# A change to a kernel

A Trainium2 kernel in raw Bass. Each change is traced through the code before it is run; then its result is given, and at the end why.

## The inputs

The reference program's inputs, by name, type and shape:

~~~text
x: float32 [16, 56, 128]
ctx_1024: float32 [16, 1500, 128]
mask_1x1xSxS2_ff0: float32 [1, 1, 56, 1500]
L0_attn_Wq: float32 [128, 128]
L0_attn_bq: float32 [128]
L0_attn_Wk: float32 [128, 128]
L0_attn_bk: float32 [128]
L0_attn_Wv: float32 [128, 128]
L0_attn_bv: float32 [128]
L0_attn_Wo: float32 [128, 128]
L0_attn_bo: float32 [128]
L0_attn_slopes: float32 [16]
L0_xattn_Wq: float32 [128, 128]
L0_xattn_bq: float32 [128]
L0_xattn_Wk: float32 [128, 128]
L0_xattn_bk: float32 [128]
L0_xattn_Wv: float32 [128, 128]
L0_xattn_bv: float32 [128]
L0_xattn_Wo: float32 [128, 128]
L0_xattn_bo: float32 [128]
L0_ffn_shared_w1: float32 [512, 128]
L0_ffn_shared_b1: float32 [512]
L0_ffn_shared_w2: float32 [128, 512]
L0_ffn_shared_b2: float32 [128]
L0_ffn_router_w: float32 [8, 128]
L0_ffn_router_b: float32 [8]
L0_ffn_spec_w1: float32 [8, 512, 128]
L0_ffn_spec_b1: float32 [8, 512]
L0_ffn_spec_w2: float32 [8, 128, 512]
L0_ffn_spec_b2: float32 [8, 128]
~~~

## The kernel

This version passes the check below. Parts that the changes do not touch are left out, as marked.

~~~python
from contextlib import ExitStack
import numpy as np
import concourse.bass as bass
from concourse import mybir
ALU = mybir.AluOpType
# ... lines 6 to 11 stand in the diff
B = 16
S = 56
TOK = B * S
NT = TOK // P
HALF = TOK // 2
H = 16
DH = P // H
PAIRS = H // 2
PQ = 2 * S
SK = 1500
KW = 125
KT = SK // KW
KC = 500
NKC = SK // KC
SKP = SK + 4
VC = DH + 1
VW = H * VC + 24
# ... lines 29 to 33 left out
SCALE = float(DH) ** -0.5
K_PART = (0, 1, 0, 1, 2, 0)
Q_PART = (0, 0, 1, 1, 0, 2)
ROWS = 16 * len(K_PART)
# ... lines 38 to 40 left out
    part = np.arange(P)
    eye = np.eye(P, dtype=np.float32)
# ... lines 43 to 52 left out
        tile, block = (h // 3, h % 3) if h < 12 else (h - 12, 3)
# ... lines 54 to 71 left out
BQ1, BK1, BV1, BQ2, BK2, BV2 = range(6)
ROW_BO1, ROW_BO2, ROW_RB, ROW_SL = 0, P, 2 * P, 2 * P + E
NROW = 2 * P + E + H
WQ1, WK1, WV1, WO1, WQ2, WK2, WV2, WO2 = range(8)
W1_AT, W2_AT, B1_AT = 0, F, 2 * F
NW = 2 * F + FC
def build(nc, x, x_t, ctx_t, mask, w_t, bias_cols, rows, router_t, experts, b2, constants, out):
    with ExitStack() as top:
        def sem(name):
            return top.enter_context(nc.semaphore(name))
        def tensors(stack):
            return lambda name, shape, dt=F32: stack.enter_context(nc.sbuf_tensor(name, shape, dt))
        sb = tensors(top)
        ps = top.enter_context(nc.psum_tensor("ps", [P, 8, 512], F32))
        const = sb("const", [P, NCONST])
        wts = sb("wts", [P, 8, P])
        bias = sb("bias", [P, 6])
        row = sb("row", [P, NROW])
        xn = sb("xn", [P, NT, P])
        xt = sb("xt", [P, TOK])
        att = sb("att", [P, TOK])
# ... lines 93 to 96 left out
        eye = c("eye")
        sel = c("sel").rearrange("p (k j m) -> p k j m", k=2, j=4)
        consts_in = sem("consts_in")
# ... lines 100 to 106 stand in the diff
        def self_attention():
            with ExitStack() as st:
                sa = tensors(st)
# ... lines 110 to 114 left out
                k_heads = [sa(f"k_heads_{u}", [P, 2, H, S]) for u in range(2)]
                sc = [sa(f"sc1_{u}", [P, H, S]) for u in range(2)]
                p_t = [sa(f"p_t_{u}", [PQ, PAIRS, P]) for u in range(2)]
# ... lines 118 to 124 stand in the diff
                alibi_ready = sem("alibi_ready")
                ones_ready = sem("ones_ready1")
# ... lines 127 to 129 left out
                v_ready = sem("v_ready1")
                scores_done = sem("scores_done1")
# ... lines 132 to 139 left out
                normed = sem("normed1")
                o_turned = sem("o_turned1")
                att_ready = sem("att_ready1")
# ... lines 143 to 155 left out
                def later(j, n):
                    return not isinstance(j, int) or j >= n
                with nc.Block() as block:
                    @block.sync
                    def _(sp):
                        sp.dma_start(xt[:, :], x_t).then_inc(x_in, 16)
                        sp.dma_start(wts[:, :, :], w_t).then_inc(x_in, 16)
                        sp.dma_start(bias[:, :], bias_cols).then_inc(x_in, 16)
# ... lines 164 to 169 stand in the diff
                    def _(pool):
# ... lines 171 to 176 stand in the diff
                            if later(j, 2):
                                pool.wait_ge(scores_done, j - 1)
# ... lines 179 to 186 left out
                            for b in range(2):
                                ks = k[:, bass.ds(j * PQ + b * S, S)]
                                nc.gpsimd.tensor_tensor(k_heads[u][:, b], ks.unsqueeze(1).to_broadcast([P, H, S]),
                                                        c("head").unsqueeze(2).to_broadcast([P, H, S]),
                                                        ALU.mult).then_inc(heads_ready, 1)
# ... lines 192 to 197 stand in the diff
                        for n, w in enumerate((WQ1, WK1)):
                            for a in range(2):
                                nc.tensor.matmul(ps[:, 2 * n + a, 0:HALF], wts[:, w, :],
                                                 xt[:, a * HALF:(a + 1) * HALF],
                                                 start=True, stop=True).then_inc(projected, 1)
# ... lines 203 to 209 stand in the diff
                            for b in range(2):
                                last = nc.tensor.matmul(ps[0:PQ, 6, b * P:(b + 1) * P],
# ... lines 212 to 217 stand in the diff
                            for a in range(2):
                                for b in range(2):
                                    last = nc.tensor.matmul(
                                        ps[64 * b:64 * b + 64, 2 * u + a, 0:HALF], q_now[u][:, b, :],
# ... lines 222 to 228 stand in the diff
                            for p in range(PAIRS):
                                last = nc.tensor.transpose(
# ... lines 231 to 240 stand in the diff
                                        ps[64 * b:64 * b + 64, 7, 2 * VC * p:2 * VC * (p + 1)],
                                        p_t[u][:, p, 64 * b:64 * b + 64],
# ... lines 243 to 250 stand in the diff
                        def exp(j, u):
                            act.wait_ge(shifted, j + 1)
                            nc.scalar.activation(sc[u][:, :, :], sc[u][:, :, :], ACT.Exp).then_inc(exp_done, 1)
                        def copy(j, u):
                            act.wait_ge(turned, j + 1)
                            if later(j, 2):
# ... lines 257 to 266 stand in the diff
                                exp(j, u)
# ... lines 268 to 275 stand in the diff
                                                    bias[:, BQ1:BQ1 + 1], SCALE, ALU.add, ALU.mult)\
                                     .then_inc(qk_ready, 1)
                        for a in range(2):
# ... lines 279 to 284 stand in the diff
                        own = c("own").rearrange("p (h d) -> p h d", d=DH)
                        for u in range(2):
                            for b in range(2):
                                nc.vector.tensor_copy(v_own[u][:, b, :, DH:VC], own[0:PQ, :, 0:1])\
# ... lines 289 to 304 stand in the diff
                            nc.vector.tensor_tensor(
                                sc[u][:, :, :].rearrange("p (a h) s -> p a (h s)", a=2),
                                ps[:, 2 * u:2 * u + 2, 0:HALF],
# ... lines 308 to 310 left out
                            nc.vector.tensor_reduce(row_max[u][:, :], sc[u][:, :, :], AX.X, ALU.max)\
                                     .then_inc(max_ready, 1)
                            dve.wait_ge(max_ready, j + 1)
                            nc.vector.tensor_tensor(sc[u][:, :, :], sc[u][:, :, :],
# ... lines 315 to 329 stand in the diff
                                ps[:, 7, 256:384].rearrange("p (b s) -> p b s", b=2)[:, :, 0:S],
                                bias[:, BV1:BV1 + 1], None, ALU.add).then_inc(att_ready, 1)
                        sweep(front, back)(dve)
        def normalise(dve, act_done, named, y, target):
            stats, mv, rstd = named["stats"], named["mv"], named["rstd"]
            for t in range(NT):
# ... lines 336 to 343 left out
            for t in range(NT):
                nc.vector.tensor_scalar(target[:, t, :], y[:, t, :], mv[:, t, 0:1], rstd[:, t:t + 1],
                                        ALU.subtract, ALU.mult).then_inc(named["normal_ready"], 1)
# ... lines 347 to 350 left out
        def norm_names(tag, sx):
            named = {n: sem(f"{n}_{tag}") for n in
# ... lines 353 to 358 left out
        def project_and_norm(tag, w, bo_at):
            with ExitStack() as st:
# ... lines 361 to 367 left out
                with nc.Block() as block:
                    @block.gpsimd
                    def _(pool):
                        nc.gpsimd.tensor_tensor(xn[:, :, :], xn[:, :, :],
                                                row[:, bo_at:bo_at + P].unsqueeze(1).to_broadcast([P, NT, P]),
                                                ALU.add).then_inc(with_bias, 1)
                    @block.tensor
                    def _(pe):
                        for t in range(NT):
                            last = nc.tensor.matmul(ps[:, t // 4, (t % 4) * P:(t % 4 + 1) * P],
                                                    att[:, t * P:(t + 1) * P], wts[:, w, :],
                                                    start=True, stop=True)
                            if t in (3, NT - 1):
                                last.then_inc(product, 1)
                        for t in range(NT):
                            pe.wait_ge(named["normal_ready"], t + 1)
                            last = nc.tensor.transpose(ps[:, 2 + t // 4, (t % 4) * P:(t % 4 + 1) * P],
                                                       xn[:, t, :], eye)
                            if t in (3, NT - 1):
                                last.then_inc(turned, 1)
                    @block.scalar
                    def _(act):
                        deviation(act, named)
                        for n, (a, z) in enumerate(((0, 4), (4, NT))):
                            act.wait_ge(turned, n + 1)
                            nc.scalar.copy(xt[:, a * P:z * P], ps[:, 2 + n, 0:(z - a) * P]).then_inc(xt_ready, 1)
                    @block.vector
                    def _(dve):
                        dve.wait_ge(with_bias, 1)
                        for n, (a, z) in enumerate(((0, 4), (4, NT))):
                            dve.wait_ge(product, n + 1)
# ... lines 399 to 429 stand in the diff
                    values[u][0:KW, 4 * n:4 * n + 4, 0:H * VC].rearrange("p t (h e) -> p t h e", e=VC)[:, :, :, 0:DH],
                    ps[0:KW, bank, :].rearrange("p (t h d) -> p t h d", t=4, d=DH))
            def k_split(dve, u, n, bank, count, names):
                hi_ready, rest_ready, mid_ready, bank_read, parts_ready = names
                cols = slice(n * KC, (n + 1) * KC)
                nc.vector.tensor_scalar(k_part[u][:, 0, cols], ps[:, bank, 0:KC], bias[:, BK2:BK2 + 1], None,
                                        ALU.add).then_inc(hi_ready, 1)
                dve.wait_ge(hi_ready, count + 1)
                nc.vector.scalar_tensor_tensor(out=k_rest[:, :], in0=ps[:, bank, 0:KC],
                                               scalar=bias[:, BK2:BK2 + 1], in1=k_part[u][:, 0, cols],
                                               op0=ALU.add, op1=ALU.subtract).then_inc(rest_ready, 1)
                dve.wait_ge(rest_ready, count + 1)
                nc.vector.tensor_copy(k_part[u][:, 1, cols], k_rest[:, :]).then_inc(mid_ready, 1)
                dve.wait_ge(mid_ready, count + 1)
# ... lines 444 to 533 stand in the diff
                bank_read = sem("proj_bank_free")
                k_hi = sem("k_hi_ready")
# ... lines 536 to 538 left out
                v_ready = sem("values_ready")
# ... lines 540 to 545 left out
                scores_done = sem("scores_done2")
# ... lines 547 to 554 left out
                att_ready = sem("att_ready2")
# ... lines 556 to 563 left out
                with nc.Block() as block:
                    @block.sync
                    def _(sp):
                        def kstack(u):
# ... lines 568 to 587 stand in the diff
                                sp.wait_ge(scores_done, batch_scored)
                                kstack(u)
                        batches(sp, body)
                    @block.gpsimd
                    def _(pool):
                        def take(b, u):
# ... lines 594 to 604 stand in the diff
                            for p in range(PAIRS):
# ... lines 606 to 609 left out
                            last.then_inc(scores_done, 1)
# ... lines 611 to 622 left out
                        def unit(kind, u, n, m, bank):
                            pe.wait_ge(bank_read, m + 1)
                            last = (k_matmul if kind == "k" else v_matmul)(pe, u, n, bank)
# ... lines 626 to 632 stand in the diff
                            unit("v", 0, n, 6 + n, 6 + n % 2)
# ... lines 634 to 641 left out
                        def body(b, u, i, load, k_next, v_next):
                            for t in range(KT):
                                if t == 0:
                                    pe.wait_ge(v_ready, 3 * b + 3)
                                    pe.wait_ge(out_free, b + 1)
                                pe.wait_ge(exp_done, KT * b + t + 1)
# ... lines 648 to 658 left out
                                if v_next and t == 4:
                                    pe.wait_ge(out_free, b + 2)
                                    pe.wait_ge(terms_ready, b + 2)
                                    nc.tensor.matmul(ps[:, 5 - u, 256:256 + H], ones[:, :], terms[:, :],
# ... lines 663 to 669 stand in the diff
                        for kind in range(2):
# ... lines 671 to 678 left out
                    def _(act):
                        def body(b, u, i, load, k_next, v_next):
                            for t in range(KT):
                                if t == 0:
                                    act.wait_ge(shift_ready, b + 1)
                                act.wait_ge(scores_done, KT * b + t + 1)
                                act.wait_ge(probs_free, KT * b + t + 1)
                                s = 2 * (t % 2)
                                nc.scalar.activation(probs[t % 3][:, :, :], ps[:, s:s + 2, 0:HALF], ACT.Exp,
                                                     bias=shift[u][:, 0:1]).then_inc(exp_done, 1)
                        batches(act, body)
# ... lines 690 to 771 left out
            with nc.Block() as block:
                @block.vector
                def _(dve):
                    nc.vector.tensor_scalar(bad[:, 0:1], worst[:, :], GUARD, None, ALU.is_le).then_inc(bad_ready, 1)
                    nc.vector.tensor_scalar(bad[:, 1:2], mask_max[:, :], 0.0, None, ALU.is_equal)\
                             .then_inc(bad_ready, 1)
                    dve.wait_ge(counted, 1)
                    nc.vector.tensor_reduce(flag_f[:, :], ps[:, 0, 0:2], AX.X, ALU.min).then_inc(flag_ready, 1)
                    dve.wait_ge(flag_ready, 1)
                    nc.vector.tensor_scalar(flag[:, :], flag_f[:, :], P - 0.5, None, ALU.is_lt)\
                             .then_inc(flag_ready, 1)
                    dve.wait_ge(flag_ready, 2)
                @block.tensor
                def _(pe):
# ... lines 786 to 794 stand in the diff
                s_all = sg("s_all", [PQ, SK])
                p_t = sg("p_t_g", [KW, KT, PQ])
# ... lines 797 to 800 left out
                inv = sg("inv_g", [PQ, 1])
# ... lines 802 to 804 left out
                mask_in = sem("mask_in_g")
                ctx_g = sem("ctx_in_g")
                proj = sem("proj_done_g")
                k_hi, k_restr, k_mid, k_ready, v_ready = (sem(f"{n}_g") for n in
                                                          ("k_hi", "k_rest", "k_mid", "k_parts", "values"))
                stack_in = sem("kstack_in_g")
                scores_done = sem("scores_done_g")
# ... lines 812 to 826 left out
                with nc.Block() as block:
                    @block.sync
                    def _(sp):
                        sp.dma_start(mask_sb[:, :], mask).then_inc(mask_in, 16)
                        def body(b):
                            def held(value):
                                return value if isinstance(value, int) else sp.snap(value)
# ... lines 834 to 841 left out
                            for n, part in enumerate(K_PART):
                                sp.dma_start(k_stack[0][16 * n:16 * n + 16, :, :], k_part[0][:, part, :])\
                                  .then_inc(stack_in, 16)
# ... lines 845 to 851 left out
                        sp.wait_ge(stored, 16 * PAIRS * B)
                        sp.dma_start(att[:, :], scratch).then_inc(back_in, 16)
                    @block.gpsimd
                    def _(pool):
                        nc.gpsimd.memset(zero_total[:, :], 0.0).then_inc(zero_ready, 1)
                    @block.tensor
                    def _(pe):
                        def body(b):
                            pe.wait_ge(ctx_g, 16 * b + 16)
# ... lines 861 to 873 stand in the diff
                                if p or not isinstance(b, int):
# ... lines 875 to 880 left out
                                last.then_inc(scores_done, 1)
# ... lines 882 to 887 left out
                                pe.wait_ge(v_ready, 3 * b + 3)
# ... lines 889 to 900 left out
                    def _(act):
                        def body(b):
                            for p in range(PAIRS):
                                act.wait_ge(max_ready, PAIRS * b + p + 1)
                                nc.scalar.activation(s_all[:, :], s_all[:, :], ACT.Exp, bias=row_max[:, 0:1],
                                                     accum_out=total[:, 0:1]).then_inc(exp_done, 1)
                        body(0)
                        with act.Fori(1, B) as b:
                            body(b)
# ... lines 910 to 957 left out
        def feed_forward(w_exp):
            with ExitStack() as st:
# ... lines 960 to 987 left out
                with nc.Block() as block:
# ... lines 989 to 1079 left out
                    def _(dve):
# ... lines 1081 to 1140 left out
                        with dve.Fori(1, NE - 1) as e:
                            add(e)
                        add(NE - 1, last=True)
# ... lines 1144 to 1154 stand in the diff
            def _(sp):
                for r in range(3):
                    sp.dma_start(w_exp[r][:, :], experts[r]).then_inc(expert_in[r], 16)
# ... lines 1158 to 1186 left out
        "mask": np.tile(of(mask_1x1xSxS2_ff0).reshape(S, SK), (2, 1)),
# ... lines 1188 to 1198 left out
~~~

## The check

Each version is built for the chip and then run in the instruction-level simulator with its race detector on. The run must end, and the outputs must be finite and agree with the reference within bounds. A version can fail by a data race, a semaphore race, a deadlock, NaN or inf, wrong values, a read of memory that it has not written, or a refusal by the build. The simulator fills memory that was never written with NaN and refuses most reads of bytes that still belong to an earlier tile. The race detector takes semaphore waits and drains, with what follows from them, as order. Queue order serves between TensorE's matmuls and transposes, except in the row-tile case below; on another engine it does not order a compute instruction's write after an earlier compute instruction's read, whatever the distance. It also counts as data races, when nothing orders them, two engines on one PSUM bank and 32-partition quadrant, reads included; two matmuls from different row tiles of one tiling mode into one bank and quadrant; and two Pool instructions in which different Q7 cores both read or both write the same 16 partitions, the cores being counted from each operand's start partition. A wait on an engine's compute instruction covers its earlier compute instructions. Most reads of SBUF or PSUM bytes last written under another tensor's name are refused, padding included.

## Change 1, to the kernel above

~~~diff
--- before.py
+++ after.py
@@ -6,6 +6,7 @@
 ACT = mybir.ActivationFunctionType
 AX = mybir.AxisListType
 F32 = mybir.dt.float32
+F32R = mybir.dt.float32r
 BF16 = mybir.dt.bfloat16
 I32 = mybir.dt.int32
 P = 128
@@ -100,7 +101,28 @@
         x_in = sem("x_in")
         ctx_in = [sem("ctx_in_even"), sem("ctx_in_odd")]
         expert_in = [sem(f"expert_in_{i}") for i in range(3)]
-        ctx_buf = [sb(f"ctx_{u}", [P, SK]) for u in range(2)]
+        attention_memory, early_memory = top.enter_context(ExitStack()), top.enter_context(ExitStack())
+        sm, se = tensors(attention_memory), tensors(early_memory)
+        ctx_buf = [sm(f"ctx_{u}", [P, SK]) for u in range(2)]
+        ctx_part = [sm(f"ctx_part_{u}", [P, 2, SK], F32R) for u in range(2)]
+        wkv_part = sm("wkv_part", [P, 2, 2, P], F32R)
+        k_part = [sm(f"k_part_{u}", [P, 3, SKP], BF16) for u in range(2)]
+        values = [sm(f"values_{u}", [P, KT, VW]) for u in range(2)]
+        ones = sm("ones", [P, P])
+        worst = sm("worst", [P, 1])
+        mask_max = sm("mask_max", [P, 1])
+        q_max = sm("q_max", [P, B])
+        q_stack = sm("q_stack", [ROWS, PAIRS, B * PQ], BF16)
+        q_wide = se("q_wide", [P, 3, B, 2, S], BF16)
+        ctx_split = sem("ctx_split")
+        mask_in = sem("mask_in")
+        def split_r(eng, whole, hi, lo, done, count):
+            eng.tensor_copy(hi, whole).then_inc(done, 1)
+            eng.wait_ge(done, count + 1)
+            eng.tensor_tensor(lo, whole, hi.bitcast(F32), ALU.subtract).then_inc(done, 1)
+        def split_ctx(pool, b, u):
+            split_r(pool, ctx_buf[u][:, :], ctx_part[u][:, 0, :], ctx_part[u][:, 1, :], ctx_split, 2 * b)
+        PARTS = ((0, 0), (0, 1), (1, 0))
         def load_ctx(sp, b, u):
             sp.dma_start(ctx_buf[u][:, :], ctx_t[bass.ds(b, 1)].rearrange("a d k -> d (a k)"))\
               .then_inc(ctx_in[u], 16)
@@ -118,7 +140,11 @@
                 v_own = [sa(f"v_own_{u}", [PQ, 2, H, VC]) for u in range(2)]
                 row_max = [sa(f"row_max1_{u}", [P, H]) for u in range(2)]
                 inv = sa("inv1", [P, H])
-                o = sa("o1", [P, P])
+                o = [sa(f"o1_{u}", [P, P]) for u in range(2)]
+                mask_sb = sa("mask_rows", [PQ, SK])
+                pads = sem("pads_ready2")
+                wkv_split = sem("wkv_split")
+                mask_done = sem("mask_max_ready")
                 projected = sem("projected1")
                 qk_ready = sem("qk_ready1")
                 pads_zero = sem("pads_zero1")
@@ -164,6 +190,7 @@
                         sp.dma_start(const[:, :], constants).then_inc(consts_in, 16)
                         sp.dma_start(row[:, :], rows).then_inc(consts_in, 16)
                         sp.dma_start(xn[:, :, :], x.rearrange("(t p) d -> p t d", p=P)).then_inc(consts_in, 16)
+                        sp.dma_start(mask_sb[:, :], mask).then_inc(mask_in, 16)
                         load_ctx(sp, 0, 0)
                         load_ctx(sp, 1, 1)
                     @block.gpsimd
@@ -171,6 +198,8 @@
                         for u in range(2):
                             nc.gpsimd.memset(q_now[u][:, :, S:64], 0.0).then_inc(pads_zero, 1)
                         nc.gpsimd.memset(eps[:, :], EPS).then_inc(pads_zero, 1)
+                        nc.gpsimd.memset(q_wide[:, :, :, :, :].rearrange("p a b h s -> p (a b h s)"), 0.0)\
+                                 .then_inc(pads, 1)
                         pool.wait_ge(qk_ready, 4)
                         pool.wait_ge(consts_in, 48)
                         def front(j, u):
@@ -192,6 +221,20 @@
                         def back(j, u):
                             pass
                         sweep(front, back)(pool)
+                        for b in range(2):
+                            pool.wait_ge(ctx_in[b], 16)
+                            split_ctx(pool, b, b)
+                            if b == 0:
+                                for n in range(2):
+                                    split_r(pool, wts[:, WK2 + n, :], wkv_part[:, 0, n, :],
+                                            wkv_part[:, 1, n, :], wkv_split, 2 * n)
+                        for u in range(2):
+                            nc.gpsimd.memset(k_part[u][:, :, SK:SKP], 0.0).then_inc(pads, 1)
+                            nc.gpsimd.memset(values[u][:, :, H * VC:VW], 0.0).then_inc(pads, 1)
+                            nc.gpsimd.memset(values[u][:, :, 0:H * VC].rearrange("p t (h e) -> p t h e", e=VC)[:, :, :, DH:VC],
+                                             1.0).then_inc(pads, 1)
+                        nc.gpsimd.memset(ones[:, :], 1.0).then_inc(pads, 1)
+                        nc.gpsimd.memset(worst[:, :], 0.0).then_inc(pads, 1)
                     @block.tensor
                     def _(pe):
                         pe.wait_ge(x_in, 48)
@@ -203,7 +246,14 @@
                         pe.wait_ge(pads_zero, 3)
                         pe.wait_ge(consts_in, 48)
                         pe.wait_ge(qk_ready, 4)
+                        def turn_o(j, u):
+                            pe.wait_ge(normed, j + 1)
+                            if later(j, 1):
+                                pe.wait_ge(att_ready, j)
+                            nc.tensor.transpose(ps[:, 7, 256:384], o[u][:, :], eye).then_inc(o_turned, 1)
                         def front(j, u):
+                            if later(j, 1):
+                                turn_p(j - 1, 1 - u)
                             pe.wait_ge(staged, j + 1)
                             if later(j, 1):
                                 pe.wait_ge(v_ready, j)
@@ -212,6 +262,8 @@
                                                         x_now[u][:, b].rearrange("p r s -> p (r s)"),
                                                         wts[:, WV1, :], start=True, stop=True)
                             last.then_inc(v_done, 1)
+                            if later(j, 2):
+                                turn_o(j - 2, u)
                             pe.wait_ge(heads_ready, 2 * j + 2)
                             if later(j, 2):
                                 pe.wait_ge(scores_biased, j - 1)
@@ -222,7 +274,7 @@
                                         k_heads[u][:, b, a * 8:a * 8 + 8, :].rearrange("p h s -> p (h s)"),
                                         start=True, stop=True)
                             last.then_inc(scores_done, 1)
-                        def back(j, u):
+                        def turn_p(j, u):
                             pe.wait_ge(exp_done, j + 1)
                             if later(j, 1):
                                 pe.wait_ge(p_t_ready, j)
@@ -231,10 +283,14 @@
                                     ps[0:PQ, 4 + p // 4, (p % 4) * P:(p % 4 + 1) * P],
                                     sc[u][:, 2 * p:2 * p + 2, :].rearrange("p h s -> p (h s)"), eye)
                             last.then_inc(turned, 1)
+                        def back(j, u):
+                            if isinstance(j, int) and j == n_pairs - 1:
+                                turn_p(j, u)
+                                turn_o(j - 1, 1 - u)
                             pe.wait_ge(p_t_ready, j + 1)
                             pe.wait_ge(v_ready, j + 1)
                             if later(j, 1):
-                                pe.wait_ge(att_ready, j)
+                                pe.wait_ge(normed, j)
                             for p in range(PAIRS):
                                 for b in range(2):
                                     last = nc.tensor.matmul(
@@ -243,8 +299,8 @@
                                         v_own[u][:, b, 2 * p:2 * p + 2, :].rearrange("p h e -> p (h e)"),
                                         start=True, stop=True)
                             last.then_inc(pv_done, 1)
-                            pe.wait_ge(normed, j + 1)
-                            nc.tensor.transpose(ps[:, 7, 256:384], o[:, :], eye).then_inc(o_turned, 1)
+                            if isinstance(j, int) and j == n_pairs - 1:
+                                turn_o(j, u)
                         sweep(front, back)(pe)
                     @block.scalar
                     def _(act):
@@ -257,10 +313,9 @@
                                 act.wait_ge(pv_done, j - 1)
                             nc.scalar.copy(p_t[u][:, :, :].rearrange("p (a n) m -> p a (n m)", a=2),
                                            ps[0:PQ, 4:6, :]).then_inc(p_t_ready, 1)
-                        exp(0, 0)
-                        exp(1, 1)
-                        copy(0, 0)
-                        copy(1, 1)
+                        for j in range(2):
+                            exp(j, j)
+                            copy(j, j)
                         with act.Fori(0, n_pairs // 2 - 1) as i:
                             for u in range(2):
                                 j = 2 * i + 2 + u
@@ -268,8 +323,8 @@
                                 copy(j, u)
                     @block.vector
                     def _(dve):
+                        nc.vector.memset(mask_max[:, :], 0.0).then_inc(mask_done, 1)
                         dve.wait_ge(x_in, 48)
-                        dve.wait_ge(consts_in, 48)
                         for a in range(2):
                             dve.wait_ge(projected, a + 1)
                             nc.vector.tensor_scalar(q[:, a * HALF:(a + 1) * HALF], ps[:, a, 0:HALF],
@@ -279,6 +334,7 @@
                             dve.wait_ge(projected, a + 3)
                             nc.vector.tensor_scalar(k[:, a * HALF:(a + 1) * HALF], ps[:, 2 + a, 0:HALF],
                                                     bias[:, BK1:BK1 + 1], None, ALU.add).then_inc(qk_ready, 1)
+                        dve.wait_ge(consts_in, 48)
                         nc.vector.tensor_tensor(alibi[:, :, :], c("dist").unsqueeze(1).to_broadcast([P, H, S]),
                                                 row[:, ROW_SL:ROW_SL + H].unsqueeze(2).to_broadcast([P, H, S]),
                                                 ALU.mult).then_inc(alibi_ready, 1)
@@ -289,16 +345,25 @@
                                          .then_inc(ones_ready, 1)
                         dve.wait_ge(ones_ready, 4)
                         dve.wait_ge(alibi_ready, 1)
+                        dve.wait_ge(mask_in, 16)
+                        dve.wait_ge(mask_done, 1)
+                        nc.vector.tensor_reduce(mask_max[0:PQ, :], mask_sb[:, :], AX.X, ALU.max,
+                                                apply_absolute_value=True).then_inc(mask_done, 1)
                         def front(j, u):
                             dve.wait_ge(v_done, j + 1)
                             if later(j, 2):
                                 dve.wait_ge(pv_done, j - 1)
+                                keep_later = True
+                            else:
+                                keep_later = False
                             for b in range(2):
                                 last = nc.vector.tensor_tensor(
                                     v_own[u][:, b, :, 0:DH],
                                     ps[0:PQ, 6, b * P:(b + 1) * P].rearrange("p (h d) -> p h d", d=DH),
                                     own[0:PQ], ALU.mult)
                             last.then_inc(v_ready, 1)
+                            if keep_later:
+                                keep(j - 2)
                             dve.wait_ge(scores_done, j + 1)
                             if later(j, 2):
                                 dve.wait_ge(turned, j - 1)
@@ -315,15 +380,20 @@
                                                     row_max[u][:, :].unsqueeze(2).to_broadcast([P, H, S]),
                                                     ALU.subtract).then_inc(shifted, 1)
                         def back(j, u):
+                            if isinstance(j, int) and j == n_pairs - 1:
+                                keep(j - 1)
                             dve.wait_ge(pv_done, j + 1)
                             pv = ps[:, 7, 0:H * VC].rearrange("p (h e) -> p h e", e=VC)
                             nc.vector.reciprocal(inv[:, :].unsqueeze(2), pv[:, :, DH:VC]).then_inc(inv_ready, 1)
                             dve.wait_ge(inv_ready, j + 1)
-                            if later(j, 1):
-                                dve.wait_ge(o_turned, j)
-                            nc.vector.tensor_tensor(o[:, :].rearrange("p (h d) -> p h d", d=DH), pv[:, :, 0:DH],
+                            if later(j, 2):
+                                dve.wait_ge(o_turned, j - 1)
+                            nc.vector.tensor_tensor(o[u][:, :].rearrange("p (h d) -> p h d", d=DH), pv[:, :, 0:DH],
                                                     inv[:, :].unsqueeze(2).to_broadcast([P, H, DH]),
                                                     ALU.mult).then_inc(normed, 1)
+                            if isinstance(j, int) and j == n_pairs - 1:
+                                keep(j)
+                        def keep(j):
                             dve.wait_ge(o_turned, j + 1)
                             nc.vector.tensor_scalar(
                                 att[:, bass.ds(j * PQ, PQ)].rearrange("p (b s) -> p b s", b=2),
@@ -399,31 +469,82 @@
                             nc.vector.tensor_tensor(y[:, a:z, :], ps[:, n, 0:(z - a) * P].rearrange("p (t d) -> p t d", d=P),
                                                     xn[:, a:z, :], ALU.add).then_inc(named["y_ready"], 1)
                         normalise(dve, None, named, y, xn)
+        def cross_queries():
+            with ExitStack() as st:
+                sq = tensors(st)
+                q = sq("q2", [P, TOK])
+                rest = sq("q_rest", [P, TOK])
+                q_part = sq("q_part", [P, 3, TOK], BF16)
+                projected = sem("projected2")
+                q_ready = sem("q_ready2")
+                hi_ready = sem("q_hi_ready")
+                rest_ready = sem("q_rest_ready")
+                mid_ready = sem("q_mid_ready")
+                lo_ready = sem("q_lo_ready")
+                spread_d = sem("q_spread_vector")
+                stack_in = sem("q_stack_in")
+                qmax_ready = sem("q_max_ready")
+                with nc.Block() as block:
+                    @block.sync
+                    def _(sp):
+                        sp.wait_ge(spread_d, 6)
+                        for n, part in enumerate(Q_PART):
+                            sp.dma_start(q_stack[16 * n:16 * n + 16, :, :],
+                                         q_wide[:, part].rearrange("p b h s -> p (b h s)")).then_inc(stack_in, 16)
+                        sp.wait_ge(stack_in, 16 * len(Q_PART))
+                    @block.tensor
+                    def _(pe):
+                        for a in range(2):
+                            nc.tensor.matmul(ps[:, a, 0:HALF], wts[:, WQ2, :], xt[:, a * HALF:(a + 1) * HALF],
+                                             start=True, stop=True).then_inc(projected, 1)
+                    @block.vector
+                    def _(dve):
+                        halves = [slice(a * HALF, (a + 1) * HALF) for a in range(2)]
+                        for a in range(2):
+                            dve.wait_ge(projected, a + 1)
+                            nc.vector.tensor_scalar(q[:, halves[a]], ps[:, a, 0:HALF], bias[:, BQ2:BQ2 + 1], SCALE,
+                                                    ALU.add, ALU.mult).then_inc(q_ready, 1)
+                        dve.wait_ge(q_ready, 2)
+                        nc.vector.tensor_copy(q_part[:, 0, :], q[:, :]).then_inc(hi_ready, 1)
+                        dve.wait_ge(hi_ready, 1)
+                        nc.vector.tensor_tensor(rest[:, :], q[:, :], q_part[:, 0, :], ALU.subtract)\
+                                 .then_inc(rest_ready, 1)
+                        dve.wait_ge(rest_ready, 1)
+                        nc.vector.tensor_copy(q_part[:, 1, :], rest[:, :]).then_inc(mid_ready, 1)
+                        dve.wait_ge(mid_ready, 1)
+                        nc.vector.tensor_tensor(q_part[:, 2, :], rest[:, :], q_part[:, 1, :], ALU.subtract)\
+                                 .then_inc(lo_ready, 1)
+                        dve.wait_ge(lo_ready, 1)
+                        for part in range(3):
+                            for h in range(2):
+                                rows_ = slice(64 * h, 64 * h + 64)
+                                nc.vector.tensor_copy(q_wide[rows_, part, :, h, :],
+                                                      q_part[rows_, part, :].rearrange("p (b s) -> p b s", s=S))\
+                                         .then_inc(spread_d, 1)
+                        nc.vector.tensor_reduce(q_max[:, :], q[:, :].rearrange("p (b s) -> p b s", s=S), AX.X,
+                                                ALU.max, apply_absolute_value=True).then_inc(qmax_ready, 1)
         def cross_attention(top_b):
             sx = tensors(top_b)
-            q_stack = sx("q_stack", [ROWS, PAIRS, B * PQ], BF16)
-            k_part = [sx(f"k_part_{u}", [P, 3, SKP], BF16) for u in range(2)]
             k_stack = [sx(f"k_stack_{u}", [ROWS, PAIRS, SKP], BF16) for u in range(2)]
-            values = [sx(f"values_{u}", [P, KT, VW]) for u in range(2)]
             k_rest = sx("k_rest", [P, KC])
             k_max = [sx(f"k_max_{u}", [P, 1]) for u in range(2)]
-            q_max = sx("q_max", [P, B])
             terms = sx("terms", [P, H])
             bound = sx("bound", [P, 1])
-            worst = sx("worst", [P, 1])
             shift = [sx(f"shift_{u}", [P, 1]) for u in range(2)]
-            ones = sx("ones", [P, P])
-            mask_max = sx("mask_max", [P, 1])
             flag = sx("flag", [P, 1], I32)
             def k_matmul(pe, u, n, bank):
-                return nc.tensor.matmul(ps[:, bank, 0:KC], wts[:, WK2, :], ctx_buf[u][:, n * KC:(n + 1) * KC],
-                                        start=True, stop=True)
+                for w, x_ in PARTS:
+                    last = nc.tensor.matmul(ps[:, bank, 0:KC], wkv_part[:, w, 0, :],
+                                            ctx_part[u][:, x_, n * KC:(n + 1) * KC],
+                                            start=(w + x_ == 0), stop=(w == 1))
+                return last
             def v_matmul(pe, u, n, bank):
                 for i in range(4):
                     t = 4 * n + i
-                    last = nc.tensor.matmul(ps[0:KW, bank, i * P:(i + 1) * P],
-                                            ctx_buf[u][:, t * KW:(t + 1) * KW], wts[:, WV2, :],
-                                            start=True, stop=True)
+                    for w, x_ in PARTS:
+                        last = nc.tensor.matmul(ps[0:KW, bank, i * P:(i + 1) * P],
+                                                ctx_part[u][:, x_, t * KW:(t + 1) * KW], wkv_part[:, w, 1, :],
+                                                start=(w + x_ == 0), stop=(w == 1))
                 return last
             def v_evacuate(u, n, bank):
                 return nc.vector.tensor_copy(
@@ -444,90 +565,11 @@
                 nc.vector.tensor_tensor(k_part[u][:, 2, cols], k_rest[:, :], k_part[u][:, 1, cols],
                                         ALU.subtract).then_inc(parts_ready, 1)
             with ExitStack() as st:
-                sq = tensors(st)
-                q = sq("q2", [P, TOK])
-                rest = sq("q_rest", [P, TOK])
-                q_part = sq("q_part", [P, 3, TOK], BF16)
-                q_wide = sq("q_wide", [P, 3, B, 2, S], BF16)
-                mask_sb = sq("mask_rows", [PQ, SK])
-                mask_in = sem("mask_in")
-                projected = sem("projected2")
-                q_ready = sem("q_ready2")
-                hi_ready = sem("q_hi_ready")
-                rest_ready = sem("q_rest_ready")
-                mid_ready = sem("q_mid_ready")
-                lo_ready = sem("q_lo_ready")
-                spread_d = sem("q_spread_vector")
-                zeroed = sem("q_wide_zero")
-                stack_in = sem("q_stack_in")
-                pads = sem("pads_ready2")
-                mask_done = sem("mask_max_ready")
-                with nc.Block() as block:
-                    @block.sync
-                    def _(sp):
-                        sp.dma_start(mask_sb[:, :], mask).then_inc(mask_in, 16)
-                        sp.wait_ge(zeroed, 1)
-                        sp.wait_ge(spread_d, 6)
-                        for n, part in enumerate(Q_PART):
-                            sp.dma_start(q_stack[16 * n:16 * n + 16, :, :],
-                                         q_wide[:, part].rearrange("p b h s -> p (b h s)")).then_inc(stack_in, 16)
-                        sp.wait_ge(stack_in, 16 * len(Q_PART))
-                    @block.tensor
-                    def _(pe):
-                        for a in range(2):
-                            nc.tensor.matmul(ps[:, a, 0:HALF], wts[:, WQ2, :], xt[:, a * HALF:(a + 1) * HALF],
-                                             start=True, stop=True).then_inc(projected, 1)
-                    @block.gpsimd
-                    def _(pool):
-                        nc.gpsimd.memset(q_wide[:, :, :, :, :].rearrange("p a b h s -> p (a b h s)"), 0.0)\
-                                 .then_inc(zeroed, 1)
-                        for u in range(2):
-                            nc.gpsimd.memset(k_part[u][:, :, SK:SKP], 0.0).then_inc(pads, 1)
-                            nc.gpsimd.memset(values[u][:, :, H * VC:VW], 0.0).then_inc(pads, 1)
-                            nc.gpsimd.memset(values[u][:, :, 0:H * VC].rearrange("p t (h e) -> p t h e", e=VC)[:, :, :, DH:VC],
-                                             1.0).then_inc(pads, 1)
-                        nc.gpsimd.memset(ones[:, :], 1.0).then_inc(pads, 1)
-                        nc.gpsimd.memset(worst[:, :], 0.0).then_inc(pads, 1)
-                    @block.vector
-                    def _(dve):
-                        halves = [slice(a * HALF, (a + 1) * HALF) for a in range(2)]
-                        for a in range(2):
-                            dve.wait_ge(projected, a + 1)
-                            nc.vector.tensor_scalar(q[:, halves[a]], ps[:, a, 0:HALF], bias[:, BQ2:BQ2 + 1], SCALE,
-                                                    ALU.add, ALU.mult).then_inc(q_ready, 1)
-                        dve.wait_ge(q_ready, 2)
-                        nc.vector.tensor_copy(q_part[:, 0, :], q[:, :]).then_inc(hi_ready, 1)
-                        dve.wait_ge(hi_ready, 1)
-                        nc.vector.tensor_tensor(rest[:, :], q[:, :], q_part[:, 0, :], ALU.subtract)\
-                                 .then_inc(rest_ready, 1)
-                        dve.wait_ge(rest_ready, 1)
-                        nc.vector.tensor_copy(q_part[:, 1, :], rest[:, :]).then_inc(mid_ready, 1)
-                        dve.wait_ge(mid_ready, 1)
-                        nc.vector.tensor_tensor(q_part[:, 2, :], rest[:, :], q_part[:, 1, :], ALU.subtract)\
-                                 .then_inc(lo_ready, 1)
-                        dve.wait_ge(lo_ready, 1)
-                        dve.wait_ge(zeroed, 1)
-                        for part in range(3):
-                            for h in range(2):
-                                rows_ = slice(64 * h, 64 * h + 64)
-                                nc.vector.tensor_copy(q_wide[rows_, part, :, h, :],
-                                                      q_part[rows_, part, :].rearrange("p (b s) -> p b s", s=S))\
-                                         .then_inc(spread_d, 1)
-                        nc.vector.tensor_reduce(q_max[:, :], q[:, :].rearrange("p (b s) -> p b s", s=S), AX.X,
-                                                ALU.max, apply_absolute_value=True).then_inc(mask_done, 1)
-                        dve.wait_ge(mask_in, 16)
-                        dve.wait_ge(pads, 8)
-                        nc.vector.memset(mask_max[:, :], 0.0).then_inc(mask_done, 1)
-                        dve.wait_ge(mask_done, 2)
-                        nc.vector.tensor_reduce(mask_max[0:PQ, :], mask_sb[:, :], AX.X, ALU.max,
-                                                apply_absolute_value=True).then_inc(mask_done, 1)
-            with ExitStack() as st:
                 sp_ = tensors(st)
                 q_now = [sp_(f"q_now2_{u}", [ROWS, PAIRS, PQ], BF16) for u in range(2)]
                 probs = [sp_(f"probs_{r}", [P, 2, HALF]) for r in range(3)]
                 outs = sp_("outs", [P, 4, B, S])
-                inv = sp_("inv2", [P, TOK])
-                num = sp_("num2", [P, TOK])
+                inv, num = xt, att
                 kstack_in = [sem("kstack_in_even"), sem("kstack_in_odd")]
                 q_now_ready = sem("q_now_ready")
                 proj_done = sem("proj_done")
@@ -568,20 +610,19 @@
                             for n, part in enumerate(K_PART):
                                 sp.dma_start(k_stack[u][16 * n:16 * n + 16, :, :], k_part[u][:, part, :])\
                                   .then_inc(kstack_in[u], 16)
+                        load_ctx(sp, 2, 0)
                         for b in range(2):
                             sp.wait_ge(k_ready, 3 * (b + 1))
                             kstack(b)
-                        sp.wait_ge(proj_done, 9)
-                        load_ctx(sp, 2, 0)
                         def held(value):
                             return value if isinstance(value, int) else sp.snap(value)
                         def body(b, u, i, load, k_next, v_next):
                             third = held(b + 3)
-                            values_made = held(6 * b + 12)
+                            split = held(2 * b + 4)
                             parts_made = held(3 * b + 9)
                             batch_scored = held(KT * b + KT)
                             if load:
-                                sp.wait_ge(proj_done, values_made)
+                                sp.wait_ge(ctx_split, split)
                                 load_ctx(sp, third, 1 - u)
                             if k_next:
                                 sp.wait_ge(k_ready, parts_made)
@@ -594,11 +635,22 @@
                             nc.gpsimd.tensor_copy(q_now[u][:, :, :], q_stack[:, :, bass.ds(b * PQ, PQ)])\
                                      .then_inc(q_now_ready, 1)
                         take(0, 0)
-                        take(1, 1)
-                        with pool.Fori(0, B // 2 - 1) as i:
+                        def body(b, u, i):
+                            if isinstance(b, int) and b == 0:
+                                pool.wait_ge(proj_done, 9)
+                            else:
+                                pool.wait_ge(proj_done, 6 * b + 6)
+                                pool.wait_ge(scores_done, KT * b)
+                            pool.wait_ge(ctx_in[u], 16 * (i + 2))
+                            take(b + 1, 1 - u)
+                            split_ctx(pool, b + 2, u)
+                        for u in range(2):
+                            body(u, u, 0)
+                        with pool.Fori(1, B // 2 - 1) as i:
                             for u in range(2):
-                                pool.wait_ge(scores_done, KT * (2 * i + 1 + u))
-                                take(2 * i + 2 + u, u)
+                                body(2 * i + u, u, i)
+                        pool.wait_ge(scores_done, KT * (B - 2))
+                        take(B - 1, 1)
                     @block.tensor
                     def _(pe):
                         def scores(u, t):
@@ -626,7 +678,6 @@
                             last.then_inc(proj_done, 1)
                         pe.sem_inc(probs_free, 3)
                         for b in range(2):
-                            pe.wait_ge(ctx_in[b], 16)
                             for n in range(3):
                                 unit("k", b, n, 3 * b + n, 6 + (3 * b + n) % 2)
                         for n in range(3):
@@ -663,7 +714,7 @@
                                                      start=True, stop=True).then_inc(bound_done, 1)
                                 if k_next and t in (5, 6, 7):
                                     if t == 5:
-                                        pe.wait_ge(ctx_in[u], 16 * (i + 2))
+                                        pe.wait_ge(ctx_split, 2 * b + 6)
                                     unit("k", u, t - 5, 6 * b + 12 + t - 5, 6 + (t - 1) % 2)
                         batches(pe, body)
                         pe.wait_ge(out_free, B + 2)
@@ -786,9 +837,9 @@
                     pe.wait_ge(bad_ready, 2)
                     nc.tensor.matmul(ps[:, 0, 0:2], ones[:, :], bad[:, :], start=True, stop=True)\
                              .then_inc(counted, 1)
-            return flag, q_stack, k_part, k_stack, values, k_matmul, v_matmul, v_evacuate, k_split
+            return flag, k_stack, k_split
         def general_cross_attention(shared):
-            _, q_stack, k_part, k_stack, values, k_matmul, v_matmul, v_evacuate, k_split = shared
+            _, k_stack, k_split = shared
             with ExitStack() as st:
                 sg = tensors(st)
                 mask_sb = sg("mask_g", [PQ, SK])
@@ -861,13 +912,19 @@
                             for n in range(3):
                                 if n == 2 or not isinstance(b, int):
                                     pe.wait_ge(k_ready, 3 * b + n - 1 if n < 2 else 3 * b + 1)
-                                k_matmul(pe, 0, n, 6 + n % 2).then_inc(proj, 1)
+                                nc.tensor.matmul(ps[:, 6 + n % 2, 0:KC], wts[:, WK2, :],
+                                                 ctx_buf[0][:, n * KC:(n + 1) * KC],
+                                                 start=True, stop=True).then_inc(proj, 1)
                             for n in range(3):
                                 if n == 0:
                                     pe.wait_ge(k_ready, 3 * b + 3)
                                 if n == 2:
                                     pe.wait_ge(v_ready, 3 * b + 1)
-                                v_matmul(pe, 0, n, 6 + n % 2).then_inc(proj, 1)
+                                for t in range(4 * n, 4 * n + 4):
+                                    last = nc.tensor.matmul(ps[0:KW, 6 + n % 2, (t % 4) * P:(t % 4 + 1) * P],
+                                                            ctx_buf[0][:, t * KW:(t + 1) * KW], wts[:, WV2, :],
+                                                            start=True, stop=True)
+                                last.then_inc(proj, 1)
                             pe.wait_ge(stack_in, 16 * len(K_PART) * (b + 1))
                             for p in range(PAIRS):
                                 j = PAIRS * b + p
@@ -1144,11 +1201,14 @@
                         normalise(dve, None, named, acc, xn)
         self_attention()
         project_and_norm("self", WO1, ROW_BO1)
+        cross_queries()
+        early_memory.close()
         with ExitStack() as cross:
             shared = cross_attention(cross)
             again = nc.values_load(shared[0][0:1, 0:1], min_val=0, max_val=1)
             with nc.If(again > 0):
                 general_cross_attention(shared)
+        attention_memory.close()
         w_exp = [sb(f"w_exp_{r}", [P, NW]) for r in range(3)]
         with nc.Block() as block:
             @block.sync
~~~

### Trace

1. Hunks in order.
- `F32R` is added.
- Two stacks: `ctx_buf`, new F32R `ctx_part` [P,2,1500] and `wkv_part`, and `k_part`, `values`, `ones`, `worst`, `mask_max`, `q_max`, `q_stack`, `q_wide` move up; new `ctx_split`, `split_r`, `split_ctx`, `PARTS`.
- `o` becomes two buffers; `mask_sb`, `pads`, `wkv_split`, `mask_done` enter self-attention.
- SP loads the mask there; Pool zeroes `q_wide`, splits both contexts and WK2/WV2, writes the pads.
- PE: `turn_p` (banks 4, 5) and `turn_o` (bank 7, columns 256:384) move into `front`; `back` waits on `normed` where it waited on `att_ready`.
- ACT prologue becomes exp, copy, exp, copy.
- DVE: mask reduce added, `consts_in` wait moved, `keep` deferred by two trips.
- `cross_queries` becomes its own function; `k_matmul` and `v_matmul` become three-term F32R groups; the old query block goes.
- `inv, num = xt, att`.
- SP body's context loads wait on `ctx_split`; Pool body splits context b+2; PE waits on `ctx_split`.
- The general path gets plain matmuls; the stacks are closed.

2. Trip order. `sweep` is left out. PE's `back` runs `turn_o(j - 1, 1 - u)` only at the last trip, and `front(j)` runs `turn_o(j - 2, u)`, which waits `normed >= j - 1`. `normed` reaches j-1 only after PE `back(j-2)`. `back(j)` needs `p_t_ready >= j + 1`, which follows `turn_p(j)`, issued in `front(j+1)`. So `back(j-2)` lies between `front(j-1)` and `front(j)`: F0, F1, B0, F2, B1, and so on. With TOK = 896 and PQ = 112 there are 8 trips, ending F7, B6, B7. This agrees with the old ACT prologue, where `exp(1, 1)` came before `copy(0, 0)`.

3. Can self-attention deadlock on the first trips? PE F0 gives `v_done` 1 and `scores_done` 1. DVE F0 gives `shifted` 1, ACT gives `exp_done` 1. PE F1 runs `turn_p(0)`, `turned` 1, and ACT copies, `p_t_ready` 1. PE B0 needs `p_t_ready` 1 and `v_ready` 1 and gives `pv_done` 1. DVE B0 gives `normed` 1. PE F2 runs `turn_p(1)`, the V matmuls, then `turn_o(0)` on `normed >= 1`, `o_turned` 1. DVE F2 runs `keep(0)` on `o_turned >= 1`, `att_ready` 1. `turn_o(1)` in F3 needs `att_ready >= 1`, given by F2. Every wait has an earlier producer.

4. Bank 7 has four users. PE `back` writes `ps[64 * b:64 * b + 64, 7, ...]` for b = 0, 1, all four quadrants. DVE `back` reads `ps[:, 7, 0:H * VC]`. `turn_o` writes `ps[:, 7, 256:384]`. `keep` reads `ps[:, 7, 256:384]` on all 128 partitions. The Trainium skill, PSUM — Partial Sum Buffer, states that two engines on one bank and quadrant collide even at disjoint columns, so columns 0:144 against 256:384 give no safety.

5. Is `turn_o(j-2)` ordered against DVE's reads of bank 7? It waits `normed >= j - 1`, the last read of DVE B(j-2), and `att_ready >= j - 2`, which is `keep(j-3)`. DVE's next reads are `keep(j-2)`, behind `o_turned >= j - 1`, and B(j-1), behind `pv_done >= j`, raised by later matmuls. Both sides hold.

6. Is the PV write ordered after `keep`? Take PE B1, which follows PE F2. `keep(0)` runs in DVE F2 once `o_turned` is 1. B1's waits:
- `p_t_ready >= 2`: ACT `copy(1)` waits `turned >= 2`, from `turn_p(1)` at the start of PE F2, which rests on `exp_done` 2 and DVE F1. That is before `keep(0)`.
- `v_ready >= 2`: raised in DVE F1.
- `normed >= 1`: raised in DVE B0, before F2.
PE F2's score waits are `heads_ready >= 6` from Pool, whose printed wait is `scores_done >= j - 1`, and `scores_biased >= 1` from DVE F0. No printed wait reaches `att_ready` 1 or any DVE instruction after `keep(0)`. Pool lines 179 to 186 are left out. The removed line `pe.wait_ge(att_ready, j)` stood exactly here and kept the PV matmuls behind the read of the turned tile.

7. Is there order the other way, `keep(0)` after B1? `keep(0)` waits only on `o_turned >= 1`, and the DVE waits ahead of it are `v_done >= 3` and `pv_done >= 1`. B1 raises `pv_done` to 2, which none of them needs. So the DVE read of bank 7 in `keep(0)` and PE's sixteen B1 matmuls into bank 7 are unordered, on every quadrant.

8. Middle and last trips. PE B4 waits `p_t_ready` 5, `v_ready` 5, `normed` 4; `keep(3)` in DVE F5 gives `att_ready` 4, first awaited by `turn_o(4)` in F6, after B4. The same gap. At j = 7, `turn_o(6)` waits `normed` 7 and `att_ready` 6, then the PV matmuls follow at once while DVE runs `keep(6)` on `o_turned >= 7`: unordered again, and close in time.

9. The `o` pair. DVE B(j) rewrites `o[u]` behind `o_turned >= j - 1`, which is `turn_o(j-2)` of the same buffer; the reader waits `normed >= j + 1`. Ordered.

10. Space during self-attention, KiB per partition: `ctx_buf` 11.7, `ctx_part` 23.4, `wkv_part` 2, `k_part` 17.6, `values` 15.8, `q_stack` 28, `q_wide` 10.5, `ones` 0.5, together about 110. Printed top tensors add about 16, and `k_heads` 14, `sc` 7, `p_t` 8, `v_own` 2.3, `mask_sb` 5.9, `q` and `k` about 7, `alibi` 3.5, `o` 1 add about 49. That is 175 against about 208 usable; `const` and lines 93 to 96, 110 to 114 are left out, so the total stays open with some 30 KiB of margin. In cross-attention `q_wide` is freed and `k_stack` adds 47.

11. F32R operands. Pool writes F32R in SBUF through `tensor_copy` and `tensor_tensor`, and both matmul operands are F32R with outputs of 500 and 128 columns. On Pool writing this type the Trainium skill does not say; a build refusal stays possible and unshown. Each group sets `start` at (0,0) and `stop` at (1,0), and finishes before the next group opens in the bank, so the sums stand.

12. Cross counts. `ctx_split` is 4 after self-attention. Pool body b splits context b+2 to 2b+6, matching PE's `2 * b + 6`. SP loads context b+3 into buffer 1-u behind `2 * b + 4`, the finished split of b+1 from that buffer. Pool's `split_ctx(b + 2, u)` waits `proj_done` 9, or 6b+6 (12 at b = 1), the same count the old SP wait used for that buffer. `mask_max` is zeroed before its reduce through `mask_done >= 1`. The uses of `inv` and `num` are left out.

13. Weighing. A refusal over F32R or space would come first but is not shown by the printed lines. The bank 7 pair of steps 6 to 8 has no wait in either direction on any schedule and arises at the second trip of the first block, before any cross-attention code. The forecast is a data race between `keep(0)` and the PV matmuls of trip 1.

Verdict before the run: it fails with a data race (chance of passing: 5 in 100).

### Result

The version failed with a data race.

~~~text
PsumBankConflict: PSUM bank conflict (core 0): PE WRITE(ps) and the earlier DVE READ(ps) both use PSUM bank 7, partitions 0-31, and nothing orders them: the earlier instruction is DVE instruction #26 and engine PE is only synchronized with DVE instructions through #23.
Prior Instruction I-464 : DVE TensorScalarPtr out=[dt.float32@att_set:R[DVE_tmp_462][[896, 128], [1, 112]]] in=[dt.float32@ps_set+3840:[[4096, 128], [64, 2], [1, 56]], dt.float32@bias_set+2:[[6, 128], [1, 1]]] op0=AluOpType.add reverse0=False op1=AluOpType.bypass reverse1=False apply_transpose=False is_tensor_scalar_addr=False is_scalar_tensor_tensor=False is_tensor_tensor_scan=False negate_second_output=False  update:S[att_ready1]++1
Current Instruction I-259 :  PE Matmult wait:S[normed1]>=R[PE_tmp_226] out=[dt.float32@ps_set+3584:[[4096, 64], [1, 18]]] in=[dt.float32@v_own_1_set:[[288, 112], [1, 18]], dt.float32@p_t_1_set:[[1024, 112], [1, 64]]] start_tensor_calc=True stop_tensor_calc=True tile_size=(128, 64) tile_position=(0, 0) 
~~~

## Trying a fix

Steps 6 to 8 found this fault. The read updating `att_ready1`, DVE instruction #26, is `keep`; the Matmult into bank 7 reads `p_t_1` and `v_own_1`. PE's wait on `normed1` reaches DVE only through #23. The wait for `att_ready` must return to `back`.

~~~diff
--- before.py
+++ after.py
@@ -291,5 +291,5 @@
                             pe.wait_ge(v_ready, j + 1)
                             if later(j, 1):
-                                pe.wait_ge(normed, j)
+                                pe.wait_ge(att_ready, j)
                             for p in range(PAIRS):
                                 for b in range(2):
~~~

`att_ready >= j` covers `keep(j - 1)` and the earlier DVE normalisation, so `normed >= j` is not lost. `keep(j - 1)` runs in DVE `front(j + 1)`, fed by PE's `front(j + 1)`, which precedes PE `back(j)`; at trip 7 DVE runs `keep(6)` before its `pv_done` wait. No cycle appears and no count or space total changes. The remaining risk is a fault in the cross-attention code that the first failure hid. Chance of passing: 86 in 100.

The patched version passed the check.

The run confirms that one wait in PE's `back` orders the PV matmuls after `keep(j - 1)` in every trip; the patched version was not run on a chip. It cures the fault. The deferred `keep`, the two `o` buffers and the cross-attention changes stay. Given up is the overlap of `keep(j - 1)` with the PV matmuls of trip j, which one shared bank does not allow. The hidden fault that the forecast feared did not show.

## Why change 1 failed

The deciding rule is in the check and in the Trainium skill, PSUM — Partial Sum Buffer: two engines on one bank and quadrant collide even at disjoint columns, here 0:144 against 256:384. A chip would raise the collision error and could read wrong values when the two overlap in time (not run).

In the passing kernel `pe.wait_ge(att_ready, j)` held the PV matmuls behind that read.

The trace in hindsight. Step 6 decided it, on step 4's bank rule, with step 7 closing the reverse order. Step 8 is false in "the PV matmuls follow at once": they first wait `p_t_ready >= 8`, `v_ready >= 8` and `normed >= 7`. None of these follows `keep(6)`, so the gap named there is real; the patched version closes it with `att_ready >= 7`. Step 2 inferred the trip order without `sweep`, and step 6 rested on left-out Pool lines; both runs agree with them. The F32R and space doubts of steps 10 and 11 are settled for the build, which accepted both versions.

To carry over. When a PSUM read is deferred to a later trip and a TensorE wait is swapped for another semaphore, check that the waits that remain still order the moved read against every matmul into the same bank and quadrant, in one direction or the other, whatever columns the matmul writes.
